# Rotary query path reworked: one projection per block with the half-swap done by on-chip copies, plus a new order of rotate, queries and the low-part splits

A Trainium2 kernel in raw Bass, reviewed for correctness before it was run.

## The reference

~~~python
import numpy as np
import jax
import jax.numpy as jnp
def _softmax(x, axis=-1):
    return jax.nn.softmax(x, axis=axis)
def _gelu(x):
    return jax.nn.gelu(x, approximate=True)
def _silu(x):
    return jax.nn.silu(x)
def _sigmoid(x):
    return jax.nn.sigmoid(x)
def _layernorm(x, axis=-1, eps=1e-05):
    m = jnp.mean(x, axis=axis, keepdims=True)
    v = jnp.var(x, axis=axis, keepdims=True)
    return (x - m) / jnp.sqrt(v + eps)
def _scatter_add(tgt, idx, src, axis=0):
    return tgt.at[idx].add(src)
def _segment_sum(src, seg, n):
    return jax.ops.segment_sum(src, seg, n)
kernel_name = 'mk_prb_d1_jaxref_r4_905203'
def setup_inputs(seed: int=0):
    np.random.seed(seed)
    _w = jnp.asarray
    def _L0_attn_setup():
        import jax, jax.numpy as jnp
        import numpy as np
        H = 16
        D_H = 128
        D_HR = 64
        THETA = 10000.0
        def rope(x, pos, theta=THETA):
            d = x.shape[-1]
            inv_freq = theta ** (-jnp.arange(0, d, 2, dtype=jnp.float32) / d)
            ang = pos.astype(jnp.float32)[:, None] * inv_freq[None, :]
            cos, sin = (jnp.cos(ang), jnp.sin(ang))
            x1, x2 = (x[..., 0::2], x[..., 1::2])
            out = jnp.stack([x1 * cos - x2 * sin, x1 * sin + x2 * cos], axis=-1)
            return out.reshape(x.shape)
        key = jax.random.key(seed)
        ks = jax.random.split(key, 9)
        d_model, d_latent = (512, 128)
        def w(k, shape):
            fan_in = shape[-1]
            return jax.random.normal(k, shape, dtype=jnp.float32) / jnp.sqrt(fan_in)
        return {'x': jax.random.normal(ks[0], (1, 512, d_model), dtype=jnp.float32), 'W_DQ': w(ks[1], (d_latent, d_model)), 'W_UQ': w(ks[2], (H * D_H, d_latent)), 'W_QR': w(ks[3], (H * D_HR, d_latent)), 'W_DKV': w(ks[4], (d_latent, d_model)), 'W_UK': w(ks[5], (H * D_H, d_latent)), 'W_UV': w(ks[6], (H * D_H, d_latent)), 'W_KR': w(ks[7], (D_HR, d_model)), 'W_O': w(ks[8], (d_model, H * D_H))}
    _L0_attn_in = _L0_attn_setup()
    def _L0_ffn_setup():
        import jax, jax.numpy as jnp
        import numpy as np
        NUM_ROUTED = 7
        TOP_K = 3
        D = 512
        H = 512
        B, S = (4, 512)
        def _expert_ffn(x, w1, wg, w2):
            return jax.nn.silu(x @ w1) * (x @ wg) @ w2
        key = jax.random.key(seed)
        ks = jax.random.split(key, 8)
        s = 0.02
        return {'x': jax.random.normal(ks[0], (B, S, D), jnp.float32), 'W1': jax.random.normal(ks[1], (NUM_ROUTED, D, H), jnp.float32) * s, 'Wg': jax.random.normal(ks[2], (NUM_ROUTED, D, H), jnp.float32) * s, 'W2': jax.random.normal(ks[3], (NUM_ROUTED, H, D), jnp.float32) * s, 'Ws1': jax.random.normal(ks[4], (D, H), jnp.float32) * s, 'Wsg': jax.random.normal(ks[5], (D, H), jnp.float32) * s, 'Ws2': jax.random.normal(ks[6], (H, D), jnp.float32) * s, 'gate_w': jax.random.normal(ks[7], (D, NUM_ROUTED), jnp.float32) * s, 'gate_b': jnp.zeros((NUM_ROUTED,), jnp.float32), 'biases': jnp.zeros((NUM_ROUTED,), jnp.float32)}
    _L0_ffn_in = _L0_ffn_setup()
    _d = {'L0_attn_x': _L0_attn_in['x'], 'L0_attn_W_DQ': _L0_attn_in['W_DQ'], 'L0_attn_W_UQ': _L0_attn_in['W_UQ'], 'L0_attn_W_QR': _L0_attn_in['W_QR'], 'L0_attn_W_DKV': _L0_attn_in['W_DKV'], 'L0_attn_W_UK': _L0_attn_in['W_UK'], 'L0_attn_W_UV': _L0_attn_in['W_UV'], 'L0_attn_W_KR': _L0_attn_in['W_KR'], 'L0_attn_W_O': _L0_attn_in['W_O'], 'L0_ffn_W1': _L0_ffn_in['W1'], 'L0_ffn_Wg': _L0_ffn_in['Wg'], 'L0_ffn_W2': _L0_ffn_in['W2'], 'L0_ffn_Ws1': _L0_ffn_in['Ws1'], 'L0_ffn_Wsg': _L0_ffn_in['Wsg'], 'L0_ffn_Ws2': _L0_ffn_in['Ws2'], 'L0_ffn_gate_w': _L0_ffn_in['gate_w'], 'L0_ffn_gate_b': _L0_ffn_in['gate_b'], 'L0_ffn_biases': _L0_ffn_in['biases']}
    _x0 = _d['L0_attn_x']
    _d['L0_attn_x'] = jax.random.normal(jax.random.fold_in(jax.random.key(seed), 1), (4, 512, 512), dtype=_x0.dtype)
    del _x0
    return _d
def reference(L0_attn_x, L0_attn_W_DQ, L0_attn_W_UQ, L0_attn_W_QR, L0_attn_W_DKV, L0_attn_W_UK, L0_attn_W_UV, L0_attn_W_KR, L0_attn_W_O, L0_ffn_W1, L0_ffn_Wg, L0_ffn_W2, L0_ffn_Ws1, L0_ffn_Wsg, L0_ffn_Ws2, L0_ffn_gate_w, L0_ffn_gate_b, L0_ffn_biases):
    def _L0_attn_ref(x, W_DQ, W_UQ, W_QR, W_DKV, W_UK, W_UV, W_KR, W_O):
        import jax, jax.numpy as jnp
        import numpy as np
        H = 16
        D_H = 128
        D_HR = 64
        THETA = 10000.0
        def rope(x, pos, theta=THETA):
            d = x.shape[-1]
            inv_freq = theta ** (-jnp.arange(0, d, 2, dtype=jnp.float32) / d)
            ang = pos.astype(jnp.float32)[:, None] * inv_freq[None, :]
            cos, sin = (jnp.cos(ang), jnp.sin(ang))
            x1, x2 = (x[..., 0::2], x[..., 1::2])
            out = jnp.stack([x1 * cos - x2 * sin, x1 * sin + x2 * cos], axis=-1)
            return out.reshape(x.shape)
        B, S, _ = x.shape
        pos = jnp.arange(S)
        c_Q = x @ W_DQ.T
        q_C = (c_Q @ W_UQ.T).reshape(B, S, H, D_H).transpose(0, 2, 1, 3)
        q_R = (c_Q @ W_QR.T).reshape(B, S, H, D_HR).transpose(0, 2, 1, 3)
        q_R = rope(q_R, pos)
        q = jnp.concatenate([q_C, q_R], axis=-1)
        c_KV = x @ W_DKV.T
        k_C = (c_KV @ W_UK.T).reshape(B, S, H, D_H).transpose(0, 2, 1, 3)
        k_R = rope(x @ W_KR.T, pos)[:, None]
        k_R = jnp.broadcast_to(k_R, (B, H, S, D_HR))
        k = jnp.concatenate([k_C, k_R], axis=-1)
        v = (c_KV @ W_UV.T).reshape(B, S, H, D_H).transpose(0, 2, 1, 3)
        d_qk = D_H + D_HR
        scores = jnp.einsum('bhqd,bhkd->bhqk', q, k)
        scores = jnp.clip(scores, -80.0, 80.0)
        causal = pos[:, None] >= pos[None, :]
        scores = jnp.where(causal[None, None], scores, -jnp.inf)
        weights = jax.nn.softmax(scores / jnp.sqrt(jnp.float32(d_qk)), axis=-1)
        attn = jnp.einsum('bhqk,bhkd->bhqd', weights, v)
        out = attn.transpose(0, 2, 1, 3).reshape(B, S, H * D_H) @ W_O.T
        return out
    def _L0_ffn_ref(x, W1, Wg, W2, Ws1, Wsg, Ws2, gate_w, gate_b, biases):
        import jax, jax.numpy as jnp
        import numpy as np
        NUM_ROUTED = 7
        TOP_K = 3
        D = 512
        H = 512
        B, S = (4, 512)
        def _expert_ffn(x, w1, wg, w2):
            return jax.nn.silu(x @ w1) * (x @ wg) @ w2
        output = _expert_ffn(x, Ws1, Wsg, Ws2)
        gate_logits = x @ gate_w + gate_b
        gate_probas = jax.nn.softmax(gate_logits, axis=-1)
        biased_probas = gate_probas + biases
        _, topk_idxs = jax.lax.top_k(biased_probas, TOP_K)
        topk_probas = jnp.take_along_axis(gate_probas, topk_idxs, axis=-1)
        topk_probas = topk_probas / jnp.sum(topk_probas, axis=-1, keepdims=True)
        for e in range(NUM_ROUTED):
            w_e = jnp.sum(topk_probas * (topk_idxs == e), axis=-1)
            output = output + _expert_ffn(x, W1[e], Wg[e], W2[e]) * w_e[..., None]
        return output
    x = L0_attn_x
    xn = _layernorm(x, axis=-1)
    x = x + _L0_attn_ref(xn, L0_attn_W_DQ, L0_attn_W_UQ, L0_attn_W_QR, L0_attn_W_DKV, L0_attn_W_UK, L0_attn_W_UV, L0_attn_W_KR, L0_attn_W_O) + _L0_ffn_ref(xn, L0_ffn_W1, L0_ffn_Wg, L0_ffn_W2, L0_ffn_Ws1, L0_ffn_Wsg, L0_ffn_Ws2, L0_ffn_gate_w, L0_ffn_gate_b, L0_ffn_biases)
    return x
_drawn_inputs = setup_inputs
def setup_inputs(seed=0):
    import zlib
    import numpy as np
    out = dict(_drawn_inputs(seed))
    spreads = {'L0_ffn_gate_b': (0.0, 2.0), 'L0_ffn_biases': (0.0, 1.244)}
    factors = {'L0_ffn_gate_w': 8.44}
    for name, (base, spread) in spreads.items():
        noise = np.random.default_rng([zlib.crc32(name.encode()), seed]).standard_normal(out[name].shape)
        drawn = base * np.exp(spread * noise) if base else spread * noise
        out[name] = jnp.asarray(drawn.astype(out[name].dtype))
    for name, factor in factors.items():
        out[name] = (out[name] * factor).astype(out[name].dtype)
    return out
~~~

## The kernel before

This version passed the check below.

Parts that the change does not touch are left out, as marked.

~~~python
from contextlib import ExitStack
import numpy as np
import concourse.bass as bass
from concourse import mybir
ALU = mybir.AluOpType
ACT = mybir.ActivationFunctionType
AX = mybir.AxisListType
F32 = mybir.dt.float32
F32R = mybir.dt.float32r
P = 128
BANK = 512
LN_EPS = 1e-5
TOP_K = 3
CLIP = 80.0
class Ticket:
    def __init__(self, sem, value):
        self.sem, self.value = sem, value
class Queue:
    def __init__(self, sem):
        self.sem, self.steps, self.count, self.waited = sem, [], 0, {}
    def wait(self, *tickets):
        for t in tickets:
            if t is None or self.waited.get(id(t.sem), 0) >= t.value:
                continue
            self.waited[id(t.sem)] = t.value
            self.steps.append(lambda eng, t=t: eng.wait_ge(t.sem, t.value))
    def do(self, make):
        self.count += 1
        self.steps.append(lambda eng: make(eng).then_inc(self.sem, 1))
        return Ticket(self.sem, self.count)
    def quiet(self, make):
        self.steps.append(lambda eng: make(eng))
    def run(self, eng):
        for step in self.steps:
            step(eng)
class Stream:
    def __init__(self, sem):
        self.sem, self.count = sem, 0
    def start(self, queue, out, in_):
        self.count += 16
        queue.steps.append(lambda eng: eng.dma_start(out, in_).then_inc(self.sem, 16))
        return Ticket(self.sem, self.count)
class Slot:
    def __init__(self, ap):
        self.ap, self.free, self.ready = ap, [], []
class Ring:
    def __init__(self, slots):
        self.slots, self.at = slots, 0
    def next(self):
        s = self.slots[self.at % len(self.slots)]
        self.at += 1
        return s
def product(pe, out, pairs, first=True, last=True):
    t = None
    for n, (a, b) in enumerate(pairs):
        start, stop = first and n == 0, last and n == len(pairs) - 1
        make = lambda eng, a=a, b=b, start=start, stop=stop: eng.matmul(out, a, b, start=start, stop=stop)
        if n == len(pairs) - 1:
            t = pe.do(make)
        else:
            pe.quiet(make)
    return t
def split3(a_hi, a_lo, b_hi, b_lo):
    return [(a_hi, b_hi), (a_hi, b_lo), (a_lo, b_hi)]
def program(nc, x, wdqt, wuq, wqrt, wqrt_swapped, wdkvt, wuk, wuv, wkrt, wot, w1, wg, w2, ws1, wsg, ws2,
            gate_w, gate_b, biases, rope_cos, rope_sin, rope_cos_t, rope_sin_t, out):
    BATCH, SEQ, D = x.shape
    TOK = BATCH * SEQ
    NT = TOK // P
    NB = TOK // BANK
    TB = BANK // P
    NE, _, HID = w1.shape
    DC, HC = D // P, HID // P
    LAT = wdqt.shape[1]
    DR = wkrt.shape[1]
    HEADS = wuq.shape[0] // P
    PAIRS = HEADS // 2
    DH = wuq.shape[0] // HEADS
    SCALE = float(1.0 / np.sqrt(np.float32(DH + DR)))
    assert SEQ == BANK and LAT == P and 2 * DR == P and DH == P and D == BANK
    x_t = x.rearrange("b (t p) d -> p (b t) d", p=P)
    out_t = out.rearrange("b (t p) d -> p (b t) d", p=P)
    with ExitStack() as whole:
        def tile(ctx, name, shape, dt=F32):
            return ctx.enter_context(nc.sbuf_tensor(name, shape, dt))
        def sem(ctx, name):
            return ctx.enter_context(nc.semaphore(name))
        pe, act, dve, pool = (Queue(sem(whole, f"{n}_done")) for n in ("pe", "act", "dve", "pool"))
        sp = Queue(None)
        def all_done():
            return [Ticket(q.sem, q.count) for q in (pe, act, dve, pool)]
        bank_slots = [Slot(whole.enter_context(nc.psum_tensor(f"bank{i}", [P, BANK], F32))[:]) for i in range(8)]
        acc = tile(whole, "acc", [P, NT, D])
        store_a = tile(whole, "store_a", [P, 16384], F32R)
        store_b = tile(whole, "store_b", [P, 16384], F32R)
        ident = tile(whole, "ident", [P, P])
        WC = 2 * LAT + DR
# ... lines 98 to 101 left out
        with ExitStack() as ctx:
            UPS, DNS = 5, 6
# ... lines 104 to 128 left out
            col = tile(ctx, "col", [P, NT, 2])
            x_in = [Stream(sem(ctx, f"x_in{t}")) for t in range(NT)]
            gate_in = Stream(sem(ctx, "gate_in"))
            wu_in = [Stream(sem(ctx, f"wu_in{n}")) for n in range(2)]
            wg_in = [Stream(sem(ctx, f"wg_in{n}")) for n in range(2)]
            wd_in = [Stream(sem(ctx, f"wd_in{n}")) for n in range(2)]
            cat_in = [Stream(sem(ctx, f"cat_in{n}")) for n in range(3)]
            x_here = {}
            def load_x(b):
                for t in range(b * TB, (b + 1) * TB):
                    x_here[t] = x_in[t].start(sp, acc[:, t, :], x_t[:, t, :])
            t = pool.do(lambda e: e.memset(ident[:], 0.0))
            pool.wait(t)
            ident_made = pool.do(lambda e: e.affine_select(
                out=ident[:], in_=ident[:], compare_op=ALU.not_equal, fill=1.0, base=0,
                pattern=[[-1, P]], channel_multiplier=1))
            half_made = pool.do(lambda e: e.memset(neg_half[:], -0.5))
            pad_made = pool.do(lambda e: e.memset(gw_raw[:], 0.0))
            up_ring = Ring(bank_slots[0:4])
            y_slots = bank_slots[4:8]
            s_ring = Ring([Slot(s_store[:, i, :]) for i in range(2)])
            def statistics(b):
                tiles = range(b * TB, (b + 1) * TB)
                for t in tiles:
                    dve.wait(x_here[t])
                    got = dve.do(lambda e, t=t: e.bn_stats(out=stats[:, t, :], in_=acc[:, t, :]))
                dve.wait(got)
                for t in tiles:
                    got = dve.do(lambda e, t=t: e.bn_aggr(out=mv[:, t, :], in_=stats[:, t, :]))
                dve.wait(got)
                var_ready = dve.do(lambda e: e.tensor_scalar(
                    var_eps[:, b * TB:(b + 1) * TB], mv[:, b * TB:(b + 1) * TB, 1], LN_EPS, None, ALU.add))
                pool.wait(var_ready, half_made)
                rstd_ready[b] = pool.do(lambda e: e.tensor_tensor(
                    rstd[:, b * TB:(b + 1) * TB], var_eps[:, b * TB:(b + 1) * TB],
                    neg_half[:, b * TB:(b + 1) * TB], ALU.pow))
            rstd_ready, xnt_ready = {}, {}
            def normalise(t):
                xn = s_ring.next()
                dve.wait(rstd_ready[t // TB], *xn.free)
                xn_ready = dve.do(lambda e: e.tensor_scalar(
                    xn.ap, acc[:, t, :], mv[:, t, 0:1], rstd[:, t:t + 1], ALU.subtract, ALU.mult))
                return t, xn, xn_ready
            def turn_rows(t, xn, xn_ready):
# ... lines 173 to 179 left out
                cols = slice(t * P, (t + 1) * P)
                act.wait(turned)
                hi = act.do(lambda e: e.activation(xnt_hi[:, :, cols], src, ACT.Copy))
                dve.wait(hi)
# ... lines 184 to 187 left out
            def load_weights(k):
# ... lines 189 to 191 left out
                cols = slice(hc * P, (hc + 1) * P)
                sp.wait(*raw_free[r])
                a = wu_in[r].start(sp, raw_up[:, r, 0], src1.rearrange("(c p) h -> p c h", p=P)[:, :, cols])
                b = wg_in[r].start(sp, raw_up[:, r, 1], srcg.rearrange("(c p) h -> p c h", p=P)[:, :, cols])
# ... lines 196 to 201 left out
                rest = dve if k == 0 else pool
                rest.wait(up_hi)
                up_lo = rest.do(lambda g: g.tensor_tensor(
                    up.ap[:, 1], raw_up[:, r], up.ap[:, 0].bitcast(F32), ALU.subtract))
                rest.wait(dn_hi)
                dn_lo = rest.do(lambda g: g.tensor_tensor(
                    dn.ap[:, 1], raw_dn[:, r], dn.ap[:, 0].bitcast(F32), ALU.subtract))
# ... lines 209 to 270 left out
            def gate():
# ... lines 272 to 278 left out
                for b in range(NB):
# ... lines 280 to 296 left out
                    rows.free = [turned]
                act.wait(turned)
                both = back.ap[:, 0:NT * 16].rearrange("p (t e) -> p t e", e=16)
                got = act.do(lambda q: q.activation(logit[:], both[:, :, 0:8], ACT.Copy))
                dve.wait(got)
                got = dve.do(lambda q: q.tensor_tensor(logit[:], both[:, :, 8:16], logit[:], ALU.add))
                back.free = [got]
# ... lines 304 to 345 left out
            NK = (NE + 1) * HC
            GATE_STEPS_A_CHUNK = 8
            AHEAD = TB + 1
# ... lines 349 to 367 left out
            for e, tb, hc in order:
# ... lines 369 to 388 left out
                if (e, tb, hc) == (NE, 1, 0):
                    w_raw = raw_up[:].rearrange("p a b c h -> p (a b c h)")[:, 0:DC * WC].rearrange(
                        "p (c n) -> p c n", c=DC)
                    sp.wait(*raw_free[0], *raw_free[1])
                    here = [cat_in[n].start(sp, w_raw[:, :, a:a + w], src.rearrange("(c p) n -> p c n", p=P))
                            for n, (a, w, src) in enumerate(((0, LAT, wdkvt), (LAT, LAT, wdqt), (2 * LAT, DR, wkrt)))]
                    act.wait(*here)
                    cat_hi = act.do(lambda q: q.activation(w_cat[:, 0], w_raw, ACT.Copy))
                    pool.wait(cat_hi)
                    cat_ready = pool.do(lambda q: q.tensor_tensor(w_cat[:, 1], w_raw, w_cat[:, 0].bitcast(F32),
                                                                  ALU.subtract))
            assert not gate_steps and loaded == NK
            down(*pending)
        lat_a = store_a[:].rearrange("p (n s t) -> p n s t", n=4, s=2)
        cq, ckvt, ckv_flat, krot = (lat_a[:, n] for n in range(4))
        ckv = ckv_flat.rearrange("p s (t l) -> p s t l", l=LAT)
        experts_done = all_done()
        with ExitStack() as ctx:
            NG = 5
            p_store = tile(ctx, "p_store", [P, NG + 1, BANK])
            p_flat = p_store[:].rearrange("p n t -> p (n t)")
            at = [0]
            def carve_small(shape):
                n = int(np.prod(shape))
                at[0] += n
                part = p_flat[:, at[0] - n:at[0]]
                names = "abc"[:len(shape)]
                return part.rearrange(f"p ({' '.join(names)}) -> p {' '.join(names)}", **dict(zip(names, shape)))
            cs, sn = carve_small((TB, P)), carve_small((TB, P))
            c32 = carve_small((2, 2 * LAT))
            kr_cos, kr_sin = carve_small((2, DR)), carve_small((2, DR))
            kr = carve_small((2, 2, DR))
            table_in = [Stream(sem(ctx, f"table_in{n}")) for n in range(2)]
            sp.wait(*experts_done)
            tables_here = [table_in[0].start(sp, cs, rope_cos), table_in[1].start(sp, sn, rope_sin)]
            for queue in (act, dve, pool):
                queue.wait(*experts_done)
            dve.wait(*tables_here)
            ring = Ring(bank_slots)
            c_ring = Ring([Slot(i) for i in range(2)])
            half = DR // 2
            def project(t):
                bank, c = ring.next(), c_ring.next()
                i = c.ap
                cols = slice(t * P, (t + 1) * P)
                pe.wait(cat_ready, *bank.free)
                pairs = []
                for d in range(DC):
                    pairs += split3(xnt_hi[:, d, cols], xnt_lo[:, d, cols], w_cat[:, 0, d, :], w_cat[:, 1, d, :])
                done = product(pe, bank.ap[:, 0:WC], pairs)
                act.wait(done, *c.free)
                act.do(lambda q: q.activation(c32[:, i, :], bank.ap[:, 0:2 * LAT], ACT.Copy))
                hi = act.do(lambda q: q.activation(ckv[:, 0, t, :], bank.ap[:, 0:LAT], ACT.Copy))
                dve.wait(hi, *c.free)
                dve.do(lambda q: q.tensor_tensor(ckv[:, 1, t, :], bank.ap[:, 0:LAT],
                                                 ckv[:, 0, t, :].bitcast(F32), ALU.subtract))
                k1, k2 = (bank.ap[:, 2 * LAT + n * half:2 * LAT + (n + 1) * half] for n in range(2))
                j = t % TB
                dve.do(lambda q: q.tensor_tensor(kr_cos[:, i, :], bank.ap[:, 2 * LAT:WC], cs[:, j, 0:DR], ALU.mult))
                dve.do(lambda q: q.tensor_tensor(kr_sin[:, i, 0:half], k2, sn[:, j, 0:half], ALU.mult))
                read = dve.do(lambda q: q.tensor_tensor(kr_sin[:, i, half:DR], k1, sn[:, j, half:DR], ALU.mult))
                bank.free = [read]
                dve.wait(read)
# ... lines 452 to 455 left out
            def turn(t, c, ready, _):
                bank, i = ring.next(), c.ap
                cols = slice(t * P, (t + 1) * P)
                pe.wait(*ready, *bank.free)
                pe.quiet(lambda q: q.transpose(bank.ap[:, 0:P], c32[:, i, 0:LAT], ident[:]))
# ... lines 461 to 464 left out
                act.wait(done)
                for n, dst in enumerate((ckvt, cq, krot)):
                    hi = act.do(lambda q, n=n, dst=dst: q.activation(
                        dst[:, 0, cols], bank.ap[:, n * P:(n + 1) * P], ACT.Copy))
                dve.wait(hi)
                for n, dst, rows in ((0, ckvt, P), (1, cq, P), (2, krot, DR)):
                    lo = dve.do(lambda q, n=n, dst=dst, rows=rows: q.tensor_tensor(
                        dst[0:rows, 1, cols], bank.ap[0:rows, n * P:(n + 1) * P],
                        dst[0:rows, 0, cols].bitcast(F32), ALU.subtract))
                bank.free = [lo]
            zeroed = pool.do(lambda q: q.memset(krot[DR:P, 1, :].bitcast(F32), 0.0))
            pool.wait(zeroed)
            held = None
            for t in range(NT):
                now = project(t)
                if held:
                    turn(*held)
                held = now
            xnt_read = Ticket(pe.sem, now[3])
            H2 = SEQ // 2
            GROUPS = [[(0, 0, H2)], [(0, H2, H2)], [(1, P, P), (3, 3 * P, P)], [(1, H2, H2)], [(2, H2, H2)]]
            assert len(GROUPS) == NG
            at = [0]
            def carve(n):
                at[0] += n
                return store_b[:, at[0] - n:at[0]]
            qc = Slot(carve(4 * SEQ).rearrange("p (s h t) -> p s h t", s=2, h=2))
            qr = Slot(carve(2 * SEQ).rearrange("p (h t) -> p h t", h=2))
            ph_slots = [Slot(carve(BANK)) for _ in range(NG)]
            pl_slots = [Slot(carve(BANK)) for _ in range(NG)]
            o_slot = Slot(carve(4 * SEQ).rearrange("p (s n h t) -> p s n h t", s=2, n=2, h=2))
            m_slots = [carve(2 * 2 * P).rearrange("p (h s l) -> p h s l", h=2, s=2) for _ in range(2)]
            v_slots = [carve(2 * 2 * D).rearrange("p (h s d) -> p h s d", h=2, s=2) for _ in range(2)]
            wr_slots = [carve(2 * 2 * P).rearrange("p (s m f) -> p s m f", s=2, m=2) for _ in range(2)]
            sum_a = tile(ctx, "sum_a", [P, 2, P])
            sum_b = tile(ctx, "sum_b", [P, 2, H2])
            rot_cos = tile(ctx, "rot_cos", [P, SEQ])
            rot_sin = tile(ctx, "rot_sin", [P, SEQ])
            rot = tile(ctx, "rot", [P, SEQ])
            cos_t = tile(ctx, "cos_t", [P, SEQ])
            sin_t = tile(ctx, "sin_t", [P, SEQ])
            raw = tile(ctx, "raw", [P, 2, 3 * P + D])
            raw_wr = tile(ctx, "raw_wr", [P, 2, P])
            ones = tile(ctx, "ones", [P, 1])
            inv_store = tile(ctx, "inv_store", [P, 2, 2 * TB])
            p_ring = Ring([Slot(p_store[:, i, :]) for i in range(NG + 1)])
            inv_ring = Ring([Slot(inv_store[:, i, :]) for i in range(2)])
            sums = Slot(None)
            rotary = Slot(None)
            const_in = [Stream(sem(ctx, f"const_in{n}")) for n in range(2)]
            raw_in = [Stream(sem(ctx, f"raw_in{n}_{i}")) for n in range(2) for i in range(4)]
            wr_in = [Stream(sem(ctx, f"wr_in{n}")) for n in range(2)]
            out_sem = [Stream(sem(ctx, f"out_sent{b}")) for b in range(NB)]
            ones_made = pool.do(lambda q: q.memset(ones[:], 1.0))
            cos_here = const_in[0].start(sp, cos_t[:], rope_cos_t)
            sin_here = const_in[1].start(sp, sin_t[:], rope_sin_t)
            bank_ring = Ring(bank_slots[0:6])
            o_banks = bank_slots[6:8]
            raw_free = [[], []]
            W = {}
            def split_bank(done, bank, hi_out, lo_out, src):
                act.wait(done)
                hi = act.do(lambda q: q.activation(hi_out, src, ACT.Copy))
                dve.wait(hi)
                lo = dve.do(lambda q: q.tensor_tensor(lo_out, src, hi_out.bitcast(F32), ALU.subtract))
                bank.free = [lo]
                return lo
            def head_weights(p, h):
                rows = slice((2 * p + h) * P, (2 * p + h + 1) * P)
                sp.wait(*raw_free[h])
                got = [raw_in[4 * h + j].start(sp, raw[:, h, a:a + w], src[rows, :]) for j, (a, w, src) in
                       enumerate(((0, P, wuq), (P, P, wuk), (2 * P, P, wuv), (3 * P, D, wot)))]
                ready = []
                for dst, a, b, w in ((m_slots[p % 2][:, h], 0, P, P), (v_slots[p % 2][:, h], 2 * P, 3 * P, D)):
                    bank = bank_ring.next()
                    pe.wait(*got, *bank.free)
                    done = pe.do(lambda q, a=a, b=b, w=w, bank=bank: q.matmul(
                        bank.ap[:, 0:w], raw[:, h, a:a + P], raw[:, h, b:b + w], start=True, stop=True))
                    ready.append(split_bank(done, bank, dst[:, 0, :], dst[:, 1, :], bank.ap[:, 0:w]))
                raw_free[h] = [done]
                W[p, h] = ready
            def rotary_weights(p):
                cols = slice(p * P, (p + 1) * P)
                sp.wait(*wr_free)
                got = [wr_in[m].start(sp, raw_wr[:, m, :], src[:, cols])
                       for m, src in enumerate((wqrt, wqrt_swapped))]
                dst = wr_slots[p % 2]
                act.wait(*got, *wr_read[p % 2])
                hi = act.do(lambda q: q.activation(dst[:, 0], raw_wr[:], ACT.Copy))
                dve.wait(hi)
                lo = dve.do(lambda q: q.tensor_tensor(dst[:, 1], raw_wr[:], dst[:, 0].bitcast(F32), ALU.subtract))
                wr_free[:] = [lo]
                W[p, "wr"] = lo
            wr_free, wr_read = [], {0: [], 1: []}
            def rotate(p, b):
                toks = slice(b * SEQ, (b + 1) * SEQ)
                w = wr_slots[p % 2]
                done = []
                two = [bank_ring.next(), bank_ring.next()]
                for m, bank in enumerate(two):
                    pe.wait(W[p, "wr"], *bank.free)
                    done.append(product(pe, bank.ap, split3(w[:, 0, m, :], w[:, 1, m, :],
                                                            cq[:, 0, toks], cq[:, 1, toks])))
                wr_read[p % 2] = [done[1]]
                dve.wait(cos_here, sin_here, done[0], *rotary.free)
                two[0].free = [dve.do(lambda q: q.tensor_tensor(rot_cos[:], two[0].ap, cos_t[:], ALU.mult))]
                dve.wait(done[1])
                two[1].free = [dve.do(lambda q: q.tensor_tensor(rot_sin[:], two[1].ap, sin_t[:], ALU.mult))]
                pool.wait(*two[1].free)
                turned = pool.do(lambda q: q.tensor_tensor(rot[:], rot_cos[:], rot_sin[:], ALU.add))
                return turned
            def rotate_high(turned):
                up, dn = slice(0, DR), slice(DR, P)
                act.wait(turned, *qr.free)
                act.do(lambda q: q.activation(qr.ap[up, 0, :], rot[up, :], ACT.Copy))
                act.do(lambda q: q.activation(qr.ap[dn, 1, :], rot[dn, :], ACT.Copy))
                hi = act.do(lambda q: q.activation(qr.ap[up, 1, :], rot[dn, :], ACT.Copy))
                dve.wait(hi)
                dve.do(lambda q: q.tensor_tensor(qr.ap[dn, 0, :], rot[up, :], qr.ap[up, 0, :].bitcast(F32),
                                                 ALU.subtract))
                lo = dve.do(lambda q: q.tensor_tensor(qr.ap[dn, 1, :], rot[dn, :], qr.ap[dn, 1, :].bitcast(F32),
                                                      ALU.subtract))
                rotary.free = [lo]
                qr.ready = [lo]
            def queries(p, b):
                toks = slice(b * SEQ, (b + 1) * SEQ)
                m = m_slots[p % 2]
                act_wait = list(qc.free)
                for h in range(2):
                    bank = bank_ring.next()
                    pe.wait(W[p, h][0], *bank.free)
                    done = product(pe, bank.ap, split3(m[:, h, 0, :], m[:, h, 1, :], cq[:, 0, toks], cq[:, 1, toks]))
                    act.wait(*act_wait)
                    qc.ready = [split_bank(done, bank, qc.ap[:, 0, h, :], qc.ap[:, 1, h, :], bank.ap)]
            def scores(b):
                pe.wait(*qc.ready, *qr.ready)
                weights, low = [], []
                def take_low(g):
                    w, hi = weights[g][0], weights[g][1]
                    eng = dve
                    eng.wait(hi, *pl_slots[g].free)
                    low.append(eng.do(lambda q: q.tensor_tensor(
                        pl_slots[g].ap, w.ap, ph_slots[g].ap.bitcast(F32), ALU.subtract)))
                for g, pieces in enumerate(GROUPS):
                    bank, w, ph = bank_ring.next(), p_ring.next(), ph_slots[g]
                    pe.wait(*bank.free)
                    off = 0
                    for k, q0, n in pieces:
                        keys = slice(b * SEQ + k * P, b * SEQ + (k + 1) * P)
                        toks = slice(q0, q0 + n)
                        pairs = split3(ckvt[:, 0, keys], ckvt[:, 1, keys], qc.ap[:, 0, :, toks], qc.ap[:, 1, :, toks])
                        pairs += [(krot[:, 0, keys], qr.ap[:, :, toks]), (krot[:, 1, keys], qr.ap[:, :, toks])]
                        done = product(pe, bank.ap[:, off:off + 2 * n].rearrange("p (h t) -> p h t", h=2), pairs)
                        off += 2 * n
                    act.wait(done, *w.free)
# ... lines 620 to 626 left out
                    if g in (0, 2, 4):
                        pool.wait(ready)
                        part = (w.ap.rearrange("p (h t) -> p h t", t=P) if g == 2
                                else w.ap.rearrange("p (h t) -> p h t", h=2)[:, :, 0:P])
                        ready = pool.do(lambda q, part=part, n=4 if g == 2 else 2: q.affine_select(
                            out=part, in_=part, compare_op=ALU.is_ge, fill=0.0, base=0,
                            pattern=[[0, n], [1, P]], channel_multiplier=-1))
                    weights.append([w, ready])
                    if g >= 2:
                        take_low(g - 2)
                qc.free = qr.free = [done]
                round_high(NG - 1, weights)
                return weights, low, take_low
            masked_at = {}
            def round_high(g, weights):
                w, ready = weights[g]
                act.wait(ready, *ph_slots[g].free)
                masked_at[g] = ready
                weights[g][1] = act.do(lambda q: q.activation(ph_slots[g].ap, w.ap, ACT.Copy))
            def add_up(weights):
                w = [x[0].ap.rearrange("p (h t) -> p h t", h=2) for x in weights]
                w1_q1 = weights[2][0].ap[:, 0:2 * P].rearrange("p (h t) -> p h t", h=2)
                w3_q3 = weights[2][0].ap[:, 2 * P:4 * P].rearrange("p (h t) -> p h t", h=2)
                pool.wait(masked_at[0], masked_at[1], masked_at[2], masked_at[3], masked_at[4], *sums.free)
                pool.do(lambda q: q.tensor_tensor(sum_a[:], w[0][:, :, P:2 * P], w1_q1, ALU.add))
                t = pool.do(lambda q: q.tensor_tensor(sum_b[:], w[1], w[3], ALU.add))
                pool.wait(t)
                t = pool.do(lambda q: q.tensor_tensor(sum_b[:], sum_b[:], w[4], ALU.add))
                pool.wait(t)
                return pool.do(lambda q: q.tensor_tensor(sum_b[:, :, P:2 * P], sum_b[:, :, P:2 * P], w3_q3, ALU.add))
            def attend(b, weights, low, summed):
                whole_bank, second = (0, H2), (P, H2)
                plan = [[(0, 0, 0, whole_bank), (2, 0, 1, second)],
                        [(1, 0, 0, whole_bank), (3, 0, 1, whole_bank), (4, 0, 2, whole_bank), (2, 2 * P, 3, second)]]
                reads = []
                for n, steps in enumerate(plan):
                    bank = o_banks[n]
                    pe.wait(*bank.free)
                    for j, (g, a, k, (c0, c1)) in enumerate(steps):
                        t = b * TB + k
                        width = c1 - c0
                        pe.wait(low[g])
                        dst = bank.ap.rearrange("p (h t) -> p h t", h=2)[:, :, c0:c1]
                        hi, lo = (s[g].ap[:, a:a + 2 * width].rearrange("p (h t) -> p h t", h=2)
                                  for s in (ph_slots, pl_slots))
                        done = product(pe, dst, split3(ckv[:, 0, t, :], ckv[:, 1, t, :], hi, lo),
                                       first=j == 0, last=j == len(steps) - 1)
                    reads.append(done)
                for s in ph_slots + pl_slots:
                    s.free = [done]
                bank, inv = bank_ring.next(), inv_ring.next()
                pe.wait(summed, ones_made, *bank.free)
                first = weights[0][0].ap.rearrange("p (h t) -> p h t", h=2)
                for h in range(2):
                    src = [first[:, h, 0:P], sum_a[:, h, :], sum_b[:, h, 0:P], sum_b[:, h, P:2 * P]]
                    for t in range(TB):
                        dens = pe.do(lambda q, c=h * TB + t, src=src[t], bank=bank: q.matmul(
                            bank.ap[:, c:c + 1], src, ones[:], start=True, stop=True))
                sums.free = [dens]
                for x, _ in weights:
                    x.free = [dens, *low]
                o_ready = []
                for n in range(2):
                    act.wait(*o_slot.free)
                    o_ready.append(split_bank(reads[n], o_banks[n], o_slot.ap[:, 0, n], o_slot.ap[:, 1, n],
                                              o_banks[n].ap.rearrange("p (h t) -> p h t", h=2)))
                dve.wait(dens, *inv.free)
# ... lines 694 to 696 left out
            def output(p, b, o_ready, inv, inverted, between=()):
                between = dict(between)
                v = v_slots[p % 2]
                for tt in range(TB):
                    for h in range(2):
                        y = bank_ring.next()
                        n, c0 = tt // 2, tt % 2 * P
                        o = o_slot.ap[:, :, n, h, c0:c0 + P]
                        pe.wait(o_ready[n], W[p, h][1], *y.free)
                        done = product(pe, y.ap, split3(o[:, 0], o[:, 1], v[:, h, 0, :], v[:, h, 1, :]))
                        t = b * TB + tt
                        dve.wait(done, inverted, acc_done.get(t))
                        y_read = dve.do(lambda q, y=y, t=t, c=h * TB + tt: q.scalar_tensor_tensor(
                            acc[:, t, :], y.ap, inv.ap[:, c:c + 1], acc[:, t, :], ALU.mult, ALU.add))
                        y.free = [y_read]
                        acc_done[t] = y_read
                        if 2 * tt + h in between:
                            between[2 * tt + h]()
                o_slot.free = [done]
                inv.free = [y_read]
                if p == PAIRS - 1:
                    sp.wait(y_read)
                    sent.append(out_sem[b].start(sp, out_t[:, b * TB:(b + 1) * TB, :],
                                                 acc[:, b * TB:(b + 1) * TB, :]))
            sent = []
            units = [(p, b) for p in range(PAIRS) for b in range(NB)]
            for queue in (act, dve, pool):
                queue.wait(xnt_read)
            rotary_weights(0)
            head_weights(0, 0)
            head_weights(0, 1)
            turn(*held)
            for s in p_ring.slots:
                s.free = all_done()
            queries(0, 0)
            rotate_high(rotate(0, 0))
            before = None
            for i, (p, b) in enumerate(units):
                after = units[i + 1] if i + 1 < len(units) else None
                weights, low, take_low = scores(b)
                if after:
                    queries(*after)
                    turned = rotate(*after)
                summed = add_up(weights)
                rest = [(0, lambda: take_low(NG - 2)), (1, lambda: take_low(NG - 1))]
                if after:
                    rest.append((6, lambda: rotate_high(turned)))
                if before:
                    output(*before, between=rest)
                else:
                    for _, step in rest:
                        step()
                if b == 1 and p + 1 < PAIRS:
                    rotary_weights(p + 1)
                    head_weights(p + 1, 0)
                if b == 2 and p + 1 < PAIRS:
                    head_weights(p + 1, 1)
                before = (p, b, *attend(b, weights, low, summed))
            output(*before)
            sp.wait(*sent)
            with nc.Block() as block:
                block.sync(lambda eng: sp.run(eng))
                block.gpsimd(lambda eng: pool.run(eng))
                block.scalar(lambda eng: act.run(eng))
                block.vector(lambda eng: dve.run(eng))
                block.tensor(lambda eng: pe.run(eng))
def rope_tables(seq, width, tile):
    inv_freq = (np.float32(10000.0) ** (-np.arange(0, width, 2, dtype=np.float32) / np.float32(width)))
    ang = np.arange(seq, dtype=np.float32)[:, None] * inv_freq.astype(np.float32)[None, :]
    c, s = np.cos(ang).astype(np.float32), np.sin(ang).astype(np.float32)
    cos = np.concatenate([c, c, c, c], axis=1).reshape(seq // tile, tile, 2 * width)
    sin = np.concatenate([-s, s, -s, s], axis=1).reshape(seq // tile, tile, 2 * width)
    cos_t, sin_t = (v.reshape(seq, 2 * width).T for v in (cos, sin))
    return cos.transpose(1, 0, 2), sin.transpose(1, 0, 2), cos_t, sin_t
def kernel(**inputs):
    import concourse.bacc as bacc
    from concourse.bass_utils import run_bass_kernel_spmd
    att, ffn = "L0_attn_", "L0_ffn_"
    a = {n: np.asarray(v) for n, v in inputs.items()}
    d_rot = a[att + "W_KR"].shape[0]
    heads = a[att + "W_QR"].shape[0] // d_rot
    wqr = a[att + "W_QR"].reshape(heads, d_rot // 2, 2, -1).transpose(0, 2, 1, 3).reshape(heads * d_rot, -1)
    wkr = a[att + "W_KR"].reshape(d_rot // 2, 2, -1).transpose(1, 0, 2).reshape(d_rot, -1)
    halves = a[att + "W_QR"].shape[0] // d_rot, 2, d_rot // 2
    wqr_swapped = wqr.reshape(*halves, -1)[:, ::-1].reshape(heads * d_rot, -1)
    cos, sin, cos_t, sin_t = rope_tables(a[att + "x"].shape[1], d_rot, 128)
    laid = {
        "x": a[att + "x"], "wdqt": a[att + "W_DQ"].T, "wuq": a[att + "W_UQ"], "wqrt": wqr.T, "wqrt_swapped": wqr_swapped.T,
        "wdkvt": a[att + "W_DKV"].T, "wuk": a[att + "W_UK"], "wuv": a[att + "W_UV"], "wkrt": wkr.T,
        "wot": a[att + "W_O"].T,
        "w1": a[ffn + "W1"], "wg": a[ffn + "Wg"], "w2": a[ffn + "W2"],
        "ws1": a[ffn + "Ws1"], "wsg": a[ffn + "Wsg"], "ws2": a[ffn + "Ws2"],
        "gate_w": a[ffn + "gate_w"], "gate_b": a[ffn + "gate_b"], "biases": a[ffn + "biases"],
        "rope_cos": cos, "rope_sin": sin, "rope_cos_t": cos_t, "rope_sin_t": sin_t,
    }
    nc = bacc.Bacc("TRN2", target_bir_lowering=False, num_devices=1)
    arrays, args = {}, []
    for name, v in laid.items():
        arrays[f"in_{name}"] = np.ascontiguousarray(v)
        args.append(nc.dram_tensor(f"in_{name}", v.shape, F32, kind="ExternalInput").ap())
    args.append(nc.dram_tensor("out_0", a[att + "x"].shape, F32, kind="ExternalOutput").ap())
    program(nc, *args)
    r = run_bass_kernel_spmd(nc, [arrays], core_ids=[0])
    return r.results[0]["out_0"]
~~~

## The change

The rotary part of the queries is now projected once per block instead of twice. The product with the pre-swapped weights is dropped, and the scalar engine copies the 32-row halves crosswise out of the same PSUM bank into `rot_sin`. The vector engine forms the cosine term, and the pool engine multiplies by the sine table in place and adds. This saves three matmuls, one PSUM bank and half the rotary weight traffic per step, and `rotate` is moved ahead of `queries` so that its longer chain starts earlier.

~~~diff
--- before.py
+++ after.py
@@ -61,9 +61,9 @@
             pe.quiet(make)
     return t
 def split3(a_hi, a_lo, b_hi, b_lo):
     return [(a_hi, b_hi), (a_hi, b_lo), (a_lo, b_hi)]
-def program(nc, x, wdqt, wuq, wqrt, wqrt_swapped, wdkvt, wuk, wuv, wkrt, wot, w1, wg, w2, ws1, wsg, ws2,
+def program(nc, x, wdqt, wuq, wqrt, wdkvt, wuk, wuv, wkrt, wot, w1, wg, w2, ws1, wsg, ws2,
             gate_w, gate_b, biases, rope_cos, rope_sin, rope_cos_t, rope_sin_t, out):
     BATCH, SEQ, D = x.shape
     TOK = BATCH * SEQ
     NT = TOK // P
@@ -494,27 +494,27 @@
             pl_slots = [Slot(carve(BANK)) for _ in range(NG)]
             o_slot = Slot(carve(4 * SEQ).rearrange("p (s n h t) -> p s n h t", s=2, n=2, h=2))
             m_slots = [carve(2 * 2 * P).rearrange("p (h s l) -> p h s l", h=2, s=2) for _ in range(2)]
             v_slots = [carve(2 * 2 * D).rearrange("p (h s d) -> p h s d", h=2, s=2) for _ in range(2)]
-            wr_slots = [carve(2 * 2 * P).rearrange("p (s m f) -> p s m f", s=2, m=2) for _ in range(2)]
+            wr_slots = [carve(2 * P).rearrange("p (s f) -> p s f", s=2) for _ in range(2)]
             sum_a = tile(ctx, "sum_a", [P, 2, P])
             sum_b = tile(ctx, "sum_b", [P, 2, H2])
             rot_cos = tile(ctx, "rot_cos", [P, SEQ])
             rot_sin = tile(ctx, "rot_sin", [P, SEQ])
             rot = tile(ctx, "rot", [P, SEQ])
             cos_t = tile(ctx, "cos_t", [P, SEQ])
             sin_t = tile(ctx, "sin_t", [P, SEQ])
             raw = tile(ctx, "raw", [P, 2, 3 * P + D])
-            raw_wr = tile(ctx, "raw_wr", [P, 2, P])
+            raw_wr = tile(ctx, "raw_wr", [P, P])
             ones = tile(ctx, "ones", [P, 1])
             inv_store = tile(ctx, "inv_store", [P, 2, 2 * TB])
             p_ring = Ring([Slot(p_store[:, i, :]) for i in range(NG + 1)])
             inv_ring = Ring([Slot(inv_store[:, i, :]) for i in range(2)])
             sums = Slot(None)
             rotary = Slot(None)
             const_in = [Stream(sem(ctx, f"const_in{n}")) for n in range(2)]
             raw_in = [Stream(sem(ctx, f"raw_in{n}_{i}")) for n in range(2) for i in range(4)]
-            wr_in = [Stream(sem(ctx, f"wr_in{n}")) for n in range(2)]
+            wr_in = Stream(sem(ctx, "wr_in"))
             out_sem = [Stream(sem(ctx, f"out_sent{b}")) for b in range(NB)]
             ones_made = pool.do(lambda q: q.memset(ones[:], 1.0))
             cos_here = const_in[0].start(sp, cos_t[:], rope_cos_t)
             sin_here = const_in[1].start(sp, sin_t[:], rope_sin_t)
@@ -543,14 +543,12 @@
                     ready.append(split_bank(done, bank, dst[:, 0, :], dst[:, 1, :], bank.ap[:, 0:w]))
                 raw_free[h] = [done]
                 W[p, h] = ready
             def rotary_weights(p):
-                cols = slice(p * P, (p + 1) * P)
                 sp.wait(*wr_free)
-                got = [wr_in[m].start(sp, raw_wr[:, m, :], src[:, cols])
-                       for m, src in enumerate((wqrt, wqrt_swapped))]
+                got = wr_in.start(sp, raw_wr[:], wqrt[:, p * P:(p + 1) * P])
                 dst = wr_slots[p % 2]
-                act.wait(*got, *wr_read[p % 2])
+                act.wait(got, *wr_read[p % 2])
                 hi = act.do(lambda q: q.activation(dst[:, 0], raw_wr[:], ACT.Copy))
                 dve.wait(hi)
                 lo = dve.do(lambda q: q.tensor_tensor(dst[:, 1], raw_wr[:], dst[:, 0].bitcast(F32), ALU.subtract))
                 wr_free[:] = [lo]
@@ -558,20 +556,23 @@
             wr_free, wr_read = [], {0: [], 1: []}
             def rotate(p, b):
                 toks = slice(b * SEQ, (b + 1) * SEQ)
                 w = wr_slots[p % 2]
-                done = []
-                two = [bank_ring.next(), bank_ring.next()]
-                for m, bank in enumerate(two):
-                    pe.wait(W[p, "wr"], *bank.free)
-                    done.append(product(pe, bank.ap, split3(w[:, 0, m, :], w[:, 1, m, :],
-                                                            cq[:, 0, toks], cq[:, 1, toks])))
-                wr_read[p % 2] = [done[1]]
-                dve.wait(cos_here, sin_here, done[0], *rotary.free)
-                two[0].free = [dve.do(lambda q: q.tensor_tensor(rot_cos[:], two[0].ap, cos_t[:], ALU.mult))]
-                dve.wait(done[1])
-                two[1].free = [dve.do(lambda q: q.tensor_tensor(rot_sin[:], two[1].ap, sin_t[:], ALU.mult))]
-                pool.wait(*two[1].free)
+                bank = bank_ring.next()
+                pe.wait(W[p, "wr"], *bank.free)
+                done = product(pe, bank.ap, split3(w[:, 0], w[:, 1], cq[:, 0, toks], cq[:, 1, toks]))
+                wr_read[p % 2] = [done]
+                act.wait(done, *rotary.free)
+                for f in range(0, P, DR):
+                    a, b, c = f, f + DR // 2, f + DR
+                    act.do(lambda q, a=a, b=b, c=c: q.activation(rot_sin[a:b, :], bank.ap[b:c, :], ACT.Copy))
+                    swapped = act.do(lambda q, a=a, b=b, c=c: q.activation(rot_sin[b:c, :], bank.ap[a:b, :], ACT.Copy))
+                dve.wait(cos_here, done, *rotary.free)
+                cosine = dve.do(lambda q: q.tensor_tensor(rot_cos[:], bank.ap, cos_t[:], ALU.mult))
+                bank.free = [cosine, swapped]
+                pool.wait(sin_here, swapped)
+                sine = pool.do(lambda q: q.tensor_tensor(rot_sin[:], rot_sin[:], sin_t[:], ALU.mult))
+                pool.wait(cosine, sine)
                 turned = pool.do(lambda q: q.tensor_tensor(rot[:], rot_cos[:], rot_sin[:], ALU.add))
                 return turned
             def rotate_high(turned):
                 up, dn = slice(0, DR), slice(DR, P)
@@ -734,12 +735,12 @@
             for i, (p, b) in enumerate(units):
                 after = units[i + 1] if i + 1 < len(units) else None
                 weights, low, take_low = scores(b)
                 if after:
+                    turned = rotate(*after)
                     queries(*after)
-                    turned = rotate(*after)
                 summed = add_up(weights)
-                rest = [(0, lambda: take_low(NG - 2)), (1, lambda: take_low(NG - 1))]
+                rest = [(1, lambda: take_low(NG - 2)), (2, lambda: take_low(NG - 1))]
                 if after:
                     rest.append((6, lambda: rotate_high(turned)))
                 if before:
                     output(*before, between=rest)
@@ -776,13 +777,11 @@
     d_rot = a[att + "W_KR"].shape[0]
     heads = a[att + "W_QR"].shape[0] // d_rot
     wqr = a[att + "W_QR"].reshape(heads, d_rot // 2, 2, -1).transpose(0, 2, 1, 3).reshape(heads * d_rot, -1)
     wkr = a[att + "W_KR"].reshape(d_rot // 2, 2, -1).transpose(1, 0, 2).reshape(d_rot, -1)
-    halves = a[att + "W_QR"].shape[0] // d_rot, 2, d_rot // 2
-    wqr_swapped = wqr.reshape(*halves, -1)[:, ::-1].reshape(heads * d_rot, -1)
     cos, sin, cos_t, sin_t = rope_tables(a[att + "x"].shape[1], d_rot, 128)
     laid = {
-        "x": a[att + "x"], "wdqt": a[att + "W_DQ"].T, "wuq": a[att + "W_UQ"], "wqrt": wqr.T, "wqrt_swapped": wqr_swapped.T,
+        "x": a[att + "x"], "wdqt": a[att + "W_DQ"].T, "wuq": a[att + "W_UQ"], "wqrt": wqr.T,
         "wdkvt": a[att + "W_DKV"].T, "wuk": a[att + "W_UK"], "wuv": a[att + "W_UV"], "wkrt": wkr.T,
         "wot": a[att + "W_O"].T,
         "w1": a[ffn + "W1"], "wg": a[ffn + "Wg"], "w2": a[ffn + "W2"],
         "ws1": a[ffn + "Ws1"], "wsg": a[ffn + "Wsg"], "ws2": a[ffn + "Ws2"],
~~~

## The check

The check is the build for the chip, then a run in the instruction-level simulator with its race detector on. The run must end, and the outputs must be finite and agree with the reference within bounds. The ways it can end:

A. it passes
B. a data race: two accesses to the same memory (SBUF, PSUM or DRAM) that nothing orders, a PSUM bank conflict among them
C. a semaphore race: a wait that different increments can meet, or an increment or clear that is not ordered with a wait and can change what the wait sees
D. deadlock or hang: instructions wait on each other for ever, whether the build finds the cycle, the simulator stops, or the run times out
E. NaN or inf turns up in an output or on the way
F. wrong values: finite, but they differ from the reference by more than the check allows
G. a read of memory that was never written or still holds another tile's data, or an access out of bounds
H. the build refuses the kernel: no space, an operand or instruction that the hardware rules do not allow, or a check of the builder such as low-precision accumulation
I. the chip stops the program with an error

## The review, before the run

**PSUM bank in `rotate`.** PE writes it with `product(pe, bank.ap, split3(...))`. Two engines then read it. ACT makes four copies after `act.wait(done, *rotary.free)`. DVE makes the cosine product after `dve.wait(cos_here, done, *rotary.free)`.

Both readers are ordered after PE. The next PE writer is ordered after both by `bank.free = [cosine, swapped]`. Nothing orders ACT against DVE: `cosine` does not wait on `swapped`, and the copies do not wait on `cosine`.

The DVE read covers partitions 0–127 and all 512 columns. Each ACT copy covers one 32-partition quadrant of the same bank, so every copy shares a bank and quadrant with the DVE read. The Trainium skill's PSUM page says that two engines on one bank and quadrant collide even when both only read.

The visible old code never did this. `split_bank`, `project` and `turn` all put `dve.wait(hi)` after the last ACT read of the bank. The old `rotate` gave each bank a single reader.

The overlap is real in time on the first trip. `rotate(0, 0)` follows `queries(0, 0)`.
- ACT is free after the second `hi`. Its four copies take about (172+512)/1.2 = 570 ns each, roughly 2.3 µs in all.
- DVE has one `lo` left, about 660 ns, and then starts `cosine` in the middle of those copies.

In later trips `round_high(NG - 1, ...)` may delay ACT past `cosine`, but that is luck, not an order. A detector that only looks for a write would let this through. One that follows the bank rule would not.

**`rot_sin`.** ACT writes it, then Pool multiplies it in place after `pool.wait(sin_here, swapped)`. `swapped` is the last of four in-order ACT steps, so it covers all four. The add follows `pool.wait(cosine, sine)`. The next ACT write waits on `rotary.free`, which is `lo` of `rotate_high`. That `lo` follows ACT `hi`, which follows `turned`. Safe.

**`rot_cos`, `rot`.** DVE waits on the same `rotary.free`. Pool's write of `rot` is ordered through `cosine`. Each iteration runs `rotate_high` before the next `rotate`. Safe.

**First use of the tiles.** ACT, DVE, Pool and SP all waited on `experts_done`. Safe.

**`raw_wr` and `wr_in`.** One stream replaces two, and each trip adds 16. `sp.wait(*wr_free)` orders each reload after `lo`, so only one transfer is in flight on the semaphore. Safe.

**`wr_slots`.** The last read by `rotate(p-1, 3)` is recorded in `wr_read`. ACT waits on it before pair p+1 overwrites the slot. Safe.

**Space.** `store_b` carving now sums to 2048+1024+5120+2048+1024+4096+512 = 15872 of 16384. Safe.

**Deadlock.** Every wait names a ticket already created, so the build order is itself a valid schedule. The new `rest` keys 1, 2 and 6 all fall within 0–7. `low[3]` and `low[4]` exist before `attend`. Safe.

**Closures.** The loop rebinds `b`, but `toks` was computed earlier. The lambdas bind `a`, `b`, `c` as defaults. Safe.

**Layout and values.** `rot_sin[0:32]` takes rows 32:64 and meets `-s`. `rot_sin[32:64]` takes rows 0:32 and meets `+s`. The second head repeats this at 64. That equals the old `wqrt_swapped` product.

**Operand rules.** The copies start at 0, 32, 64 and 96 with 32 partitions each. Partition-shifted ACT copies were already used in `rotate_high`. Pool touches only SBUF.

**Written state.** `product` fills the whole [128, 512] bank before either reader starts. Safe.

**Least trust:** the unordered ACT and DVE reads of one PSUM bank in `rotate`. The only open question is whether the detector counts two reads as a bank conflict.

A 0.37, B 0.54, C 0.01, D 0.01, E 0.01, F 0.02, G 0.01, H 0.02, I 0.01

Forecast: B

## The result

The version failed with a data race.

~~~text
PsumBankConflict: PSUM bank conflict (core 0): DVE READ(bank0) and the earlier Activation READ(bank0) both use PSUM bank 0, partitions 0-31, and nothing orders them: the earlier instruction is Activation instruction #436 and engine DVE is only synchronized with Activation instructions through #434. Two engines may not access one 2048-byte PSUM bank within the same 32-partition quadrant at the same time, reads included and whether or not their bytes overlap (here partitions 0-31 on Activation and 0-127 on DVE): the bank is one single-ported RAM per partition and the hardware does not arbitrate. On trn2 the NEFF runs to completion and NRT reports TRAINIUM_NC_ERROR_TYPE_PSUM_COLLISION (NRT_EXEC_COMPLETED_WITH_ERR, code 1004), a colliding read can return corrupted data and a colliding Activation or DVE write is mostly dropped; measured for every pairing of a PE write, an Activation read or write and a DVE read or write in one block, clean across quadrants and across banks. Order the two with a semaphore wait, or put them on different banks. (neuron-cc's scheduler fences such pairs, in a pass concourse does not run; Tile serializes the accesses to each PSUM bank.)
Prior Instruction I-1904 : ACT Activation out=[dt.float32@rot_sin_set+16384:[[512, 32], [1, 512]]] in=[dt.float32@bank0_set:[[512, 32], [1, 512]], 0, 1, 0] func=ActivationFunctionType.Copy  update:S[act_done]++1
Current Instruction I-4734 : DVE TensorTensor wait:S[pe_done]>=895 out=[dt.float32@rot_cos_set:[[512, 128], [1, 512]]] in=[dt.float32@bank0_set:[[512, 128], [1, 512]], dt.float32@cos_t_set:[[512, 128], [1, 512]]] op=AluOpType.mult  update:S[dve_done]++1
~~~

## The repair

A later version passed the same check. Against the failing version:

~~~diff
--- before.py
+++ after.py
@@ -555,26 +555,26 @@
                 W[p, "wr"] = lo
             wr_free, wr_read = [], {0: [], 1: []}
             def rotate(p, b):
                 toks = slice(b * SEQ, (b + 1) * SEQ)
                 w = wr_slots[p % 2]
                 bank = bank_ring.next()
                 pe.wait(W[p, "wr"], *bank.free)
                 done = product(pe, bank.ap, split3(w[:, 0], w[:, 1], cq[:, 0, toks], cq[:, 1, toks]))
                 wr_read[p % 2] = [done]
-                act.wait(done, *rotary.free)
+                dve.wait(cos_here, done, *rotary.free)
+                cosine = dve.do(lambda q: q.tensor_tensor(rot_cos[:], bank.ap, cos_t[:], ALU.mult))
+                act.wait(cosine, *rotary.free)
                 for f in range(0, P, DR):
                     a, b, c = f, f + DR // 2, f + DR
                     act.do(lambda q, a=a, b=b, c=c: q.activation(rot_sin[a:b, :], bank.ap[b:c, :], ACT.Copy))
                     swapped = act.do(lambda q, a=a, b=b, c=c: q.activation(rot_sin[b:c, :], bank.ap[a:b, :], ACT.Copy))
-                dve.wait(cos_here, done, *rotary.free)
-                cosine = dve.do(lambda q: q.tensor_tensor(rot_cos[:], bank.ap, cos_t[:], ALU.mult))
-                bank.free = [cosine, swapped]
+                bank.free = [swapped]
                 pool.wait(sin_here, swapped)
                 sine = pool.do(lambda q: q.tensor_tensor(rot_sin[:], rot_sin[:], sin_t[:], ALU.mult))
                 pool.wait(cosine, sine)
                 turned = pool.do(lambda q: q.tensor_tensor(rot[:], rot_cos[:], rot_sin[:], ALU.add))
                 return turned
             def rotate_high(turned):
                 up, dn = slice(0, DR), slice(DR, P)
                 act.wait(turned, *qr.free)
                 act.do(lambda q: q.activation(qr.ap[up, 0, :], rot[up, :], ACT.Copy))
~~~

## Which parts matter

Each of these was run through the same check:

- only the part of the repair at lines 564 to 564 (from `act.wait(done, *rotary.free)`) of the failing version: failed with a data race ("RaceCondition: Single-core race (core 0) / WRITE(rot_cos) without proper synchronization with prior op WRITE(rot_cos) which is DVE instruction #640, but this WRITE is only synchronized with DVE instructions through #633. / Prior Instruction I-4671 : DVE TensorTensor wait:S[pe_done]>=895 out=[dt.float32@rot_cos_set:[[512, 128], [1, 512]]] in=[dt.float32@bank0_set:[[512, 128], [1, 512]], dt.float32@cos_t_set:[[512, 128], [1, 512]]] op=AluOpType.mult  update:S[dve_done]++1")

## Why

The fault lies in `rotate`, where one PSUM bank now has two readers on different engines. PE fills the bank with `done = product(pe, bank.ap, split3(...))`. ACT then makes four half-swap copies after `act.wait(done, *rotary.free)`. DVE forms the cosine product after `dve.wait(cos_here, done, *rotary.free)`. Both readers are ordered behind PE, and neither is ordered against the other.

`bank.free = [cosine, swapped]` protects only the next PE writer. It says nothing about the two readers. The version before gave each rotary bank a single reader, DVE, so the question did not arise.

**How the message follows from the code.** The prior instruction writes `rot_sin_set+16384`. Rows are 512 elements, so this is row 32: the copy `rot_sin[b:c, :]` from `bank.ap[a:b, :]` at `f = 0`, which reads partitions 0–31. It is ACT #436, so the copy before it is #435.

DVE knows ACT only through #434. In `rotate(0, 0)`, the ACT step just before the copies is the second `hi` of `queries(0, 0)`, on which DVE waits inside `split_bank`. That is #434, and the gap of two fits the first call.

In a later call the last ACT step that DVE waits for inside `scores` is the last `exps`, and at least `round_high(NG - 1)` lies between that and the copies. The gap would then be larger. The missing order is nevertheless the same in every call.

The DVE read covers partitions 0–127, so it shares quadrants with all four copies. Why the tool names the second copy and not the first is not shown.

**The repair.** It moves the cosine product ahead of the copies and replaces ACT's wait with `act.wait(cosine, *rotary.free)`. Since `cosine` itself waits on `done`, ACT is still behind PE. The two reads are now serialised by a semaphore, which cures the conflict rather than hiding it.

Deleting the old `dve.wait` and `cosine` lines belongs to the same move. The run with only the change at line 564 shows this. The cosine product is then issued twice, and both copies write `rot_cos`. The second `dve.wait` adds no step, because `Queue.wait` skips values it has already waited for. ACT waits on the first product, but DVE does not wait on it before it issues the second. Hence the race of `WRITE(rot_cos)` with DVE #640.

In that partial version the duplicate also reads the bank with no order against the copies. By the code the original conflict would therefore remain, although the tool reported the write race first.

`bank.free = [swapped]` only tidies up: `swapped` now follows `cosine`, so waiting on it covers both. Keeping the old list should also be safe (not run). `*rotary.free` in the new ACT wait is redundant, as it names an earlier DVE value than `cosine`.

The merged weight load, the smaller `wr_slots`, the new order of `rotate` and `queries`, and the changed `rest` keys are untouched by the repair. They stand in the version that passed.

The opposite order, with DVE waiting on `swapped`, should also remove the conflict (not run). The evidence does not show how much time either order costs, or whether the two reads overlapped in simulated time. The message states only that nothing orders them.

## On a chip

Yes, whenever the two reads overlap in time: the Trainium skill's PSUM page reports ScalarE reads against VectorE reads on one bank and quadrant as measured collisions, with status 1004 at the end of the run and mostly wrong data in the colliding reads. Whether they overlap in a given call depends on timing, and this kernel was not run on a chip.

## The review in hindsight

The review named the fault, the lines and the letter. The deciding step was to list the readers of the bank after `product` and to see that "`cosine` does not wait on `swapped`, and the copies do not wait on `cosine`". It then applied the bank and quadrant rule instead of looking for a write.

Comparing with `split_bank`, `project` and `turn`, which all place `dve.wait(hi)` after the last ACT read, showed that the new code broke a habit of the kernel. The review also picked `rotate(0, 0)` as the exposed call, and the instruction numbers in the message fit that call.

The one point left open was whether the detector counts two reads as a conflict. The message settles it with "reads included". The visible code could not have answered that. The estimated overlap of the copies with the cosine product was not needed, since the tool objects to the missing order itself.

## What to carry to other kernels

When a change gives a PSUM bank a second reader on another engine, and the two reads share a 32-partition quadrant, order the two readers against each other, and not only each of them after the matmul and before the next one. The Trainium skill's PSUM page counts read against read on one bank and quadrant as a collision, whichever columns are read. A free list with both tickets guards the next writer and leaves the readers unordered. When an instruction is moved to create such an order, remove the old copy as well: in the partial run the old copy, left on the same engine, raced with the moved one.
